# A change to a kernel

A Trainium2 kernel in raw Bass. Each change is traced through the code before it is run; then its result is given, and at the end why.

## The inputs

From the reference program:

~~~python
kernel_name = 'mk_rec_standalone_d1_rec_r8_511c1a'
~~~

The reference program's inputs, by name, type and shape:

~~~text
r_x_dense: float32 [512, 13]
r_x_sparse: int32 [512, 26]
L0_rec_emb_tables: float32 [26, 6250, 64]
L0_rec_w1: float32 [2002, 2002]
L0_rec_b1: float32 [2002]
L0_rec_w2: float32 [2002, 1]
L0_rec_b2: float32 [1]
~~~

## The kernel

This version passes the check below.

~~~python
from contextlib import ExitStack
import concourse.bass as bass
from concourse import mybir
ALU = mybir.AluOpType
ACT = mybir.ActivationFunctionType
AX = mybir.AxisListType
F32 = mybir.dt.float32
F32R = mybir.dt.float32r
I32 = mybir.dt.int32
U32 = mybir.dt.uint32
P = 128
BATCH, DENSE, FIELDS, VOCAB, K = 512, 13, 26, 6250, 64
PAIRS = FIELDS * (FIELDS - 1) // 2
HID = DENSE + FIELDS * K + PAIRS
BT = BATCH // P
ZT = FIELDS // 2
ROWS_G = FIELDS * FIELDS
HALF = FIELDS // 2
BLOCK_A = [9, 9, 7]
INNER = [n * HALF for n in BLOCK_A]
IT = len(BLOCK_A)
NT = ZT + IT
INNER_AT = [0, 0, DENSE]
ONES_AT = DENSE + INNER[-1]
KROWS = [P] * ZT + INNER[:-1] + [ONES_AT + 1]
CHUNKS = [[(0, 502), (502, 500)], [(1002, 500), (1502, 500)]]
HALF_AT = [0, 1002]
HALF_W = [1002, 1000]
HW = max(HALF_W)
RAW = 5
HL = 5
GROUPS = P // 4
PER_BANK = 4
ROUNDS = GROUPS // PER_BANK
AUX = 6
LEAD = 3
WARM = 20
FETCH = 14
PIECES = ([(0, t, h) for t in range(ZT) for h in (0, 1)]
          + [(0, t, h) for h in (1, 0) for t in range(ZT, NT)]
          + [(1, t, 1) for t in range(NT)] + [(2, t, 0) for t in range(NT)])
PIECE = {key: n for n, key in enumerate(PIECES)}
CELLS = {(0, 0): {0: 0, 1: 4}, (0, 1): {0: 2},
         (1, 1): {1: 0, 2: 2, 3: 4},
         (2, 0): {2: 0, 3: 2}}
RINGED = [n for n, (ph, t, h) in enumerate(PIECES) if t < ZT]
def products(ph, t):
    return [("product", PIECE[ph, t, h], bt) for h in ((0, 1) if ph == 0 else (2 - ph,)) for bt in CELLS[ph, h]]
def inner_products(ph, h, bt):
    return [("product", PIECE[ph, t, h], bt) for t in range(ZT, NT)]
def mixed(a, b):
    out = []
    for n in range(max(len(a), len(b))):
        out += a[n:n + 1] + b[n:n + 1]
    return out
def make_steps():
    def gram(bt):
        return [("gram", bt, rnd) for rnd in range(ROUNDS)]
    todo = [("transpose", 0, 0)]
    for t in range(ZT - 1):
        p = products(0, t)
        todo += p[:-1] + [("transpose", 0, t + 1)] + p[-1:]
    p = products(0, ZT - 1)
    todo += gram(0) + [("bounce", 0)] + gram(1) + [("bounce", 1), ("constants",)] + p[:2] + [("inner", 0)] + p[2:]
    todo += inner_products(0, 1, 0)
    todo += mixed(inner_products(0, 0, 0), [("transpose", 1, 0), ("inner", 1)])
    todo += mixed(inner_products(0, 0, 1), [("transpose", 1, t) for t in (1, 2, 3)])
    for t in range(ZT - 4):
        p = products(1, t)
        todo += p[:-1] + [("transpose", 1, t + 4)] + p[-1:]
    p = [s for t in range(ZT - 4, ZT) for s in products(1, t)]
    for bt in (2, 3):
        g = gram(bt)
        for n in range(0, ROUNDS, 2):
            todo += [p.pop(0)] + g[n:n + 2]
        todo += [("bounce", bt)]
    todo += p[:4] + [("inner", 2)] + p[4:]
    todo += inner_products(1, 1, 1) + inner_products(1, 1, 2) + [("inner", 3)] + inner_products(1, 1, 3)
    todo += [s for t in range(NT) for s in products(2, t)]
    steps, begun, split, loaded = [], 1 - LEAD, 0, 0
    left = [len(CELLS[ph, h]) for ph, t, h in PIECES]
    bounced = 0
    for step in todo:
        if step[0] == "product":
            begun = max(begun, step[1])
        while True:
            if (split < min(begun + LEAD, len(PIECES) - 1) + 1 and (split < HL or left[split - HL] == 0)
                    and (bounced >= 2 or split not in INNER_FIRST)
                    and (split not in RINGED or RINGED.index(split) < loaded)):
                steps.append(("split", split))
                split += 1
            elif (loaded < len(RINGED) and RINGED[loaded] <= begun + FETCH
                  and (loaded < RAW or RINGED[loaded - RAW] < split)):
                steps.append(("load", loaded))
                loaded += 1
            else:
                break
        steps.append(step)
        if step[0] == "product":
            left[step[1]] -= 1
        bounced += step[0] == "bounce"
    return steps
INNER_FIRST = [n for n, (ph, t, h) in enumerate(PIECES) if ph == 0 and t >= ZT]
STEPS = make_steps()
PRODUCTS = [s[1:] for s in STEPS if s[0] == "product"]
TRANSPOSES = [s[1:] for s in STEPS if s[0] == "transpose"]
SPLITS = [s for s in STEPS if s[0] in ("transpose", "inner")]
GRAMS = [s[1:] for s in STEPS if s[0] == "gram"]
AUX_USES = [[s for s in STEPS if s[0] in ("transpose", "gram") and s[2] % 2 == b] for b in range(2)]
COMPLETE = {}
for _k, (_n, _bt) in enumerate(PRODUCTS):
    if PIECES[_n][1] == NT - 1:
        COMPLETE[_k] = (PIECES[_n][0], CELLS[PIECES[_n][0], PIECES[_n][2]][_bt])
DRAINS = list(COMPLETE.values())
def split_count(bt, t):
    return SPLITS.index(("transpose", bt // 2, t) if t < ZT else ("inner", bt)) + 1
def transposed_count(pair, t):
    return TRANSPOSES.index((pair, t)) + 1
def gram_count(bt, rnd):
    return GRAMS.index((bt, rnd)) + 1
def products_through(n):
    return max(k for k, p in enumerate(PRODUCTS) if p[0] == n) + 1
def build(nc, x_dense, x_sparse, emb, w1, b1, w2, b2, w_rows, out, gram_dram):
    with ExitStack() as ctx:
        def sb(name, shape, dt):
            return ctx.enter_context(nc.sbuf_tensor(name, shape, dt))
        def sem(name):
            return ctx.enter_context(nc.semaphore(name))
        x_idx = sb("x_idx", [P, BT, FIELDS], I32)
        field_base = sb("field_base", [P, BT, FIELDS], I32)
        wrap = sb("wrap", [P, BT, FIELDS], F32)
        wrapped = sb("wrapped", [P, BT, FIELDS], F32)
        clamped = sb("clamped", [P, BT, FIELDS], F32)
        row_idx = sb("row_idx", [P, BT, FIELDS], U32)
        w_row_idx = sb("w_row_idx", [P, IT], U32)
        dense = sb("dense", [P, BT, DENSE], F32)
        ones = sb("ones", [P, P], F32)
        ident = sb("ident", [P, P], F32)
        E = sb("E", [P, ZT, 2, 2, K], F32)
        ET = sb("ET", [P, GROUPS, 4, 32], F32)
        G = sb("G", [P, FIELDS, P], F32)
        x_in = sb("x_in", [P, BT, IT, P], F32)
        x_hi = sb("x_hi", [P, NT, BATCH], F32R)
        x_lo = sb("x_lo", [P, NT, BATCH], F32R)
        w_raw = sb("w_raw", [P, RAW, HW], F32)
        w_in = sb("w_in", [P, IT, HID], F32)
        w_hi = sb("w_hi", [P, HL, HW], F32R)
        w_lo = sb("w_lo", [P, HL, HW], F32R)
        w2_all = sb("w2_all", [P, HID], F32)
        b2_all = sb("b2_all", [P, 1], F32)
        parts = sb("parts", [P, BT, 4], F32)
        logit = sb("logit", [P, BT], F32)
        result = sb("result", [P, BT], F32)
        bank = [ctx.enter_context(nc.psum_tensor(f"bank{n}", [P, 512], F32)) for n in range(8)]
        idx_landed = sem("idx_landed")
        base_ready = sem("base_ready")
        idx_step = sem("idx_step")
        idx_ready = sem("idx_ready")
        w_row_idx_landed = sem("w_row_idx_landed")
        bias_landed = sem("bias_landed")
        consts_landed = sem("consts_landed")
        dense_landed = sem("dense_landed")
        ones_ready = sem("ones_ready")
        ident_ready = sem("ident_ready")
        et_pad_ready = sem("et_pad_ready")
        ones_row_ready = sem("ones_row_ready")
        w_in_landed = sem("w_in_landed")
        e_landed = [sem(f"e_landed{t}") for t in range(ZT)]
        w_landed = [sem(f"w_landed{n}") for n in range(RAW)]
        dense_transposed = sem("dense_transposed")
        dense_copied = sem("dense_copied")
        e_transposed = sem("e_transposed")
        et0_ready = sem("et0_ready")
        et1_ready = sem("et1_ready")
        x_hi_ready = sem("x_hi_ready")
        x_split = sem("x_split")
        w_hi_ready = sem("w_hi_ready")
        w_split = sem("w_split")
        products_done = sem("products_done")
        drained = sem("drained")
        gram_done = sem("gram_done")
        g_copied_act = sem("g_copied_act")
        g_copied_dve = sem("g_copied_dve")
        g_stored = sem("g_stored")
        x_in_landed = [sem(f"x_in_landed{bt}") for bt in range(BT)]
        logit_ready = sem("logit_ready")
        result_ready = sem("result_ready")
        out_stored = sem("out_stored")
        emb_rows = emb.rearrange("f v k -> (f v) k")
        z_rows = w1[DENSE:DENSE + FIELDS * K, :].rearrange("(t p) n -> t p n", p=P)
        def w_source(n):
            ph, t, h = PIECES[n]
            if t < ZT:
                return w_raw[0:P, RINGED.index(n) % RAW, 0:HALF_W[h]]
            return w_in[0:KROWS[t], t - ZT, HALF_AT[h]:HALF_AT[h] + HALF_W[h]]
        def w_parts(n):
            ph, t, h = PIECES[n]
            return (w_hi[0:KROWS[t], n % HL, 0:HALF_W[h]], w_lo[0:KROWS[t], n % HL, 0:HALF_W[h]])
        def x_parts(pair, t):
            b = slice(2 * pair * P, (2 * pair + 2) * P)
            return x_hi[:, t, b], x_lo[:, t, b]
        INNER_PARTS = [(KROWS[ZT], slice(0, IT - 1)), (KROWS[NT - 1], slice(IT - 1, IT))]
        def x_inner_parts(bt, rows, tiles):
            b = slice(bt * P, (bt + 1) * P)
            return [x[0:rows, ZT + tiles.start:ZT + tiles.stop, b] for x in (x_hi, x_lo)]
        def et_view(src, r, f):
            return src[64 * f:64 * f + 64, r * P:(r + 1) * P].rearrange("k (s g) -> k s g", s=4)
        def et_place(r, t, f):
            return ET[64 * r:64 * r + 64, :, :, 2 * t + f].rearrange("k g s -> k s g")
        def gram_view(src, s):
            v = src[32 * s:32 * s + FIELDS, 0:PER_BANK * 4 * FIELDS]
            return v.rearrange("i (g s j) -> i g s j", g=PER_BANK, s=4)[:, :, s, :]
        def gram_place(r, s, rnd):
            v = G[32 * r:32 * r + FIELDS, :, 32 * s + PER_BANK * rnd:32 * s + PER_BANK * (rnd + 1)]
            return v.rearrange("i j g -> i g j")
        block = ctx.enter_context(nc.Block())
        @block.sync
        def _(sp):
            sp.dma_start(x_idx[:], x_sparse.rearrange("(p t) f -> p t f", t=BT)).then_inc(idx_landed, 16)
            for step in STEPS:
                if step[0] == "load":
                    m = step[1]
                    ph, t, h = PIECES[RINGED[m]]
                    if m == 4:
                        sp.wait_ge(e_landed[0], 64)
                    if m >= RAW:
                        sp.wait_ge(w_split, RINGED[m - RAW] + 1)
                    sp.dma_start(w_source(RINGED[m]), z_rows[t, :, HALF_AT[h]:HALF_AT[h] + HALF_W[h]])\
                      .then_inc(w_landed[m % RAW], 16)
                    if m == RAW - 1:
                        sp.dma_start(w_in[ONES_AT:ONES_AT + 1, IT - 1, :], b1.rearrange("(a n) -> a n", a=1))\
                          .then_inc(bias_landed, 16)
                if step[0] == "constants":
                    sp.dma_start(w2_all[:], w2.rearrange("n o -> (o n)").partition_broadcast(P))\
                      .then_inc(consts_landed, 16)
                    sp.dma_start(b2_all[:], b2.partition_broadcast(P)).then_inc(consts_landed, 16)
                if step[0] == "bounce":
                    bt = step[1]
                    r = bt % 2
                    sp.wait_ge(g_copied_act, gram_count(bt, ROUNDS - 1))
                    sp.wait_ge(g_copied_dve, gram_count(bt, ROUNDS - 1))
                    sp.dma_start(gram_dram[bt].rearrange("(i j) b -> i j b", i=FIELDS), G[32 * r:32 * r + FIELDS])\
                      .then_inc(g_stored, 16)
                    sp.wait_ge(g_stored, 16 * (bt + 1))
                    if bt == 0:
                        sp.wait_ge(ones_row_ready, 1)
                    a0 = 0
                    for m, n in enumerate(BLOCK_A):
                        flat = gram_dram[bt, (FIELDS + 1) * a0:(FIELDS + 1) * (a0 + n), :]
                        sp.dma_start(x_in[INNER_AT[m]:INNER_AT[m] + INNER[m], bt, m, :],
                                     flat.rearrange("(a d) b -> a d b", a=n)[:, 1:1 + HALF, :])\
                          .then_inc(x_in_landed[bt], 16)
                        a0 += n
            sp.wait_ge(result_ready, 1)
            sp.dma_start(out.rearrange("(p t) o -> p (t o)", t=BT), result[:]).then_inc(out_stored, 16)
            sp.wait_ge(out_stored, 16)
        @block.gpsimd
        def _(pool):
            nc.gpsimd.iota(field_base[:], [[0, BT], [VOCAB, FIELDS]], base=0, channel_multiplier=0)\
              .then_inc(base_ready, 1)
            nc.gpsimd.memset(ones[:], 1.0).then_inc(ones_ready, 1)
            nc.gpsimd.memset(ET[:, :, :, FIELDS:32], 0.0).then_inc(et_pad_ready, 1)
            pool.wait_ge(ones_ready, 1)
            nc.gpsimd.affine_select(out=ident[:], in_=ones[:], compare_op=ALU.is_equal, fill=0.0, base=0,
                                    pattern=[[-1, P]], channel_multiplier=1).then_inc(ident_ready, 1)
            pool.wait_ge(idx_ready, 1)
            for pair in range(2):
                for t in range(ZT):
                    if pair == 1:
                        pool.wait_ge(e_transposed, transposed_count(0, t))
                    for r in range(2):
                        for f in range(2):
                            at = row_idx[:, 2 * pair + r, 2 * t + f:2 * t + f + 1]
                            nc.gpsimd.indirect_dma_start(
                                out=E[:, t, r, f, :], out_offset=None, in_=emb_rows,
                                in_offset=bass.IndirectOffsetOnAxis(ap=at, axis=0)).then_inc(e_landed[t], 16)
                if pair == 0:
                    pool.wait_ge(w_row_idx_landed, 16)
                    for m in range(IT):
                        n = INNER_AT[m] + INNER[m]
                        nc.gpsimd.indirect_dma_start(
                            out=w_in[0:n, m, :], out_offset=None, in_=w1,
                            in_offset=bass.IndirectOffsetOnAxis(ap=w_row_idx[0:n, m:m + 1], axis=0))\
                          .then_inc(w_in_landed, 16)
        @block.scalar
        def _(act):
            act.dma_start(dense[:], x_dense.rearrange("(p t) d -> p t d", t=BT))\
               .then_inc(dense_landed, 16)
            act.dma_start(w_row_idx[:], w_rows).then_inc(w_row_idx_landed, 16)
            act.wait_ge(dense_transposed, 1)
            nc.scalar.copy(x_in[0:DENSE, :, IT - 1, :],
                           bank[AUX][0:DENSE, :].rearrange("p (a b) -> p a b", a=BT)).then_inc(dense_copied, 1)
            for step in STEPS:
                if step[0] == "split":
                    n = step[1]
                    if PIECES[n][1] < ZT:
                        m = RINGED.index(n)
                        act.wait_ge(w_landed[m % RAW], 16 * (m // RAW + 1))
                    else:
                        act.wait_ge(w_in_landed, 16 * IT)
                        act.wait_ge(bias_landed, 16)
                    if n >= HL:
                        act.wait_ge(products_done, products_through(n - HL))
                    nc.scalar.copy(w_parts(n)[0], w_source(n)).then_inc(w_hi_ready, 1)
                if step[0] == "transpose":
                    pair, t = step[1:]
                    src = bank[AUX + t % 2]
                    act.wait_ge(e_transposed, transposed_count(pair, t))
                    nc.scalar.copy(x_parts(pair, t)[0], src[:, 0:2 * P]).then_inc(x_hi_ready, 1)
                    if pair == 1:
                        act.wait_ge(gram_done, gram_count(1, ROUNDS - 1))
                    for r in ((0,), (0, 1))[pair]:
                        for f in range(2):
                            last = nc.scalar.copy(et_place(r, t, f), et_view(src, r, f))
                    last.then_inc(et0_ready, 1)
                if step[0] == "gram":
                    bt, rnd = step[1:]
                    act.wait_ge(gram_done, gram_count(bt, rnd))
                    if bt >= 2:
                        act.wait_ge(g_stored, 16 * (bt - 1))
                    for s in (0, 1):
                        last = nc.scalar.copy(gram_place(bt % 2, s, rnd), gram_view(bank[AUX + rnd % 2], s))
                    last.then_inc(g_copied_act, 1)
                if step[0] == "inner":
                    bt = step[1]
                    act.wait_ge(x_in_landed[bt], 16 * IT)
                    if bt == 0:
                        act.wait_ge(dense_copied, 1)
                        act.wait_ge(ones_row_ready, 1)
                    for rows, tiles in INNER_PARTS:
                        last = nc.scalar.copy(x_inner_parts(bt, rows, tiles)[0], x_in[0:rows, bt, tiles, :])
                    last.then_inc(x_hi_ready, 1)
            act.wait_ge(logit_ready, 1)
            act.wait_ge(consts_landed, 32)
            nc.scalar.activation(result[:], logit[:], ACT.Sigmoid, bias=b2_all[:, 0:1]).then_inc(result_ready, 1)
        @block.vector
        def _(dve):
            dve.wait_ge(idx_landed, 16)
            nc.vector.tensor_scalar(wrap[:], x_idx[:], 0.0, float(VOCAB), ALU.is_lt, ALU.mult).then_inc(idx_step, 1)
            dve.wait_ge(idx_step, 1)
            nc.vector.tensor_tensor(wrapped[:], x_idx[:], wrap[:], ALU.add).then_inc(idx_step, 1)
            dve.wait_ge(idx_step, 2)
            nc.vector.tensor_scalar(clamped[:], wrapped[:], 0.0, float(VOCAB - 1), ALU.max, ALU.min)\
              .then_inc(idx_step, 1)
            dve.wait_ge(idx_step, 3)
            dve.wait_ge(base_ready, 1)
            nc.vector.tensor_tensor(row_idx[:], clamped[:], field_base[:], ALU.add).then_inc(idx_ready, 1)
            nc.vector.memset(x_in[96:ONES_AT + 1, :, IT - 1, :], 1.0).then_inc(ones_row_ready, 1)
            for step in STEPS:
                if step[0] == "split":
                    n = step[1]
                    dve.wait_ge(w_hi_ready, n + 1)
                    hi, lo = w_parts(n)
                    nc.vector.tensor_tensor(lo, w_source(n), hi.bitcast(F32), ALU.subtract).then_inc(w_split, 1)
                if step[0] == "transpose":
                    pair, t = step[1:]
                    dve.wait_ge(x_hi_ready, SPLITS.index(step) + 1)
                    dve.wait_ge(et0_ready, transposed_count(pair, t))
                    hi, lo = x_parts(pair, t)
                    nc.vector.tensor_tensor(lo, bank[AUX + t % 2][:, 0:2 * P], hi.bitcast(F32), ALU.subtract)\
                      .then_inc(x_split, 1)
                    if pair == 0:
                        for f in range(2):
                            last = nc.vector.tensor_copy(et_place(1, t, f), et_view(bank[AUX + t % 2], 1, f))
                        last.then_inc(et1_ready, 1)
                if step[0] == "gram":
                    bt, rnd = step[1:]
                    dve.wait_ge(gram_done, gram_count(bt, rnd))
                    if bt >= 2:
                        dve.wait_ge(g_stored, 16 * (bt - 1))
                    for s in (2, 3):
                        last = nc.vector.tensor_copy(gram_place(bt % 2, s, rnd), gram_view(bank[AUX + rnd % 2], s))
                    last.then_inc(g_copied_dve, 1)
                if step[0] == "inner":
                    bt = step[1]
                    dve.wait_ge(x_hi_ready, SPLITS.index(step) + 1)
                    for rows, tiles in INNER_PARTS:
                        hi, lo = x_inner_parts(bt, rows, tiles)
                        last = nc.vector.tensor_tensor(lo, x_in[0:rows, bt, tiles, :], hi.bitcast(F32), ALU.subtract)
                    last.then_inc(x_split, 1)
                if step[0] == "product" and PIECES[step[1]][1] == NT - 1:
                    n, bt = step[1:]
                    ph, t, h = PIECES[n]
                    if (ph, CELLS[ph, h][bt]) == DRAINS[0]:
                        dve.wait_ge(consts_landed, 32)
                    dve.wait_ge(products_done, PRODUCTS.index((n, bt)) + 1)
                    for q, (at, width) in enumerate(CHUNKS[h]):
                        cell = bank[CELLS[ph, h][bt] + q][:, 0:width]
                        nc.vector.scalar_tensor_tensor(
                            out=cell, in0=cell, scalar=0.0, in1=w2_all[:, at:at + width], op0=ALU.max,
                            op1=ALU.mult, accum_out=parts[:, bt, 2 * h + q:2 * h + q + 1]).then_inc(drained, 1)
            dve.wait_ge(drained, 2 * len(DRAINS))
            nc.vector.tensor_reduce(logit[:], parts[:], AX.X, ALU.add).then_inc(logit_ready, 1)
        @block.tensor
        def _(pe):
            pe.wait_ge(ident_ready, 1)
            pe.wait_ge(dense_landed, 16)
            for bt in range(BT):
                last = nc.tensor.transpose(bank[AUX][0:DENSE, bt * P:(bt + 1) * P], dense[:, bt, :], ident[:])
            last.then_inc(dense_transposed, 1)
            for n in range(WARM):
                nc.tensor.matmul(bank[0][:, 0:P], ident[:], ones[:], start=True, stop=True)
            def wait_aux(step):
                uses = AUX_USES[step[2] % 2]
                n = uses.index(step)
                if n == 0:
                    if step[2] % 2 == 0:
                        pe.wait_ge(dense_copied, 1)
                elif uses[n - 1][0] == "transpose":
                    pair, t = uses[n - 1][1:]
                    if pair == 0:
                        pe.wait_ge(et1_ready, transposed_count(pair, t))
                    else:
                        pe.wait_ge(x_split, split_count(2 * pair, t))
                else:
                    pe.wait_ge(g_copied_act, gram_count(*uses[n - 1][1:]))
                    pe.wait_ge(g_copied_dve, gram_count(*uses[n - 1][1:]))
            for step in STEPS:
                if step[0] == "transpose":
                    pair, t = step[1:]
                    pe.wait_ge(e_landed[t], 64 * (pair + 1))
                    wait_aux(step)
                    for r in range(2):
                        last = nc.tensor.transpose(bank[AUX + t % 2][:, r * P:(r + 1) * P],
                                                   E[:, t, r, :, :].rearrange("p f k -> p (f k)"), ident[:])
                    last.then_inc(e_transposed, 1)
                if step[0] == "gram":
                    bt, rnd = step[1:]
                    r = bt % 2
                    wait_aux(step)
                    if rnd == 0:
                        if bt == 1:
                            pe.wait_ge(et1_ready, ZT)
                        else:
                            pe.wait_ge(et0_ready, ZT * (bt // 2 + 1))
                        if bt == 0:
                            pe.wait_ge(et_pad_ready, 1)
                    for q in range(PER_BANK):
                        e = ET[64 * r:64 * r + 64, PER_BANK * rnd + q]
                        last = nc.tensor.matmul(
                            bank[AUX + rnd % 2][:, q * 4 * FIELDS:(q + 1) * 4 * FIELDS],
                            e.rearrange("k s f -> k (s f)"), e[:, :, 0:FIELDS], start=True, stop=True)
                    last.then_inc(gram_done, 1)
                if step[0] == "product":
                    n, bt = step[1:]
                    ph, t, h = PIECES[n]
                    b0 = CELLS[ph, h][bt]
                    pe.wait_ge(w_split, n + 1)
                    pe.wait_ge(x_split, split_count(bt, t))
                    if t == 0 and ph > 0:
                        pe.wait_ge(drained, 2 * (DRAINS.index((ph - 1, b0)) + 1))
                    hi, lo = w_parts(n)
                    xh = x_hi[0:KROWS[t], t, bt * P:(bt + 1) * P]
                    xl = x_lo[0:KROWS[t], t, bt * P:(bt + 1) * P]
                    for m, (x, w) in enumerate(((xh, hi), (xh, lo), (xl, hi))):
                        for q, (at, width) in enumerate(CHUNKS[h]):
                            cols = slice(at - HALF_AT[h], at - HALF_AT[h] + width)
                            last = nc.tensor.matmul(bank[b0 + q][:, 0:width], x, w[:, cols],
                                                    start=(t == 0 and m == 0), stop=(t == NT - 1 and m == 2))
                    last.then_inc(products_done, 1)
def kernel(r_x_dense, r_x_sparse, L0_rec_emb_tables, L0_rec_w1, L0_rec_b1, L0_rec_w2, L0_rec_b2):
    import numpy as np
    import concourse.bacc as bacc
    from concourse.bass_utils import run_bass_kernel_spmd
    triu = {}
    for i in range(FIELDS):
        for j in range(i + 1, FIELDS):
            triu[i, j] = DENSE + FIELDS * K + len(triu)
    w_rows = np.zeros((P, IT), np.uint32)
    w_rows[0:DENSE, IT - 1] = np.arange(DENSE)
    a0 = 0
    for m, n in enumerate(BLOCK_A):
        for a in range(n):
            for d in range(HALF):
                i, j = divmod((FIELDS + 1) * (a0 + a) + d + 1, FIELDS)
                w_rows[INNER_AT[m] + a * HALF + d, m] = triu[min(i, j), max(i, j)]
        a0 += n
    arrays = {
        "x_dense": np.ascontiguousarray(r_x_dense), "x_sparse": np.ascontiguousarray(r_x_sparse),
        "emb": np.ascontiguousarray(L0_rec_emb_tables), "w1": np.ascontiguousarray(L0_rec_w1),
        "b1": np.ascontiguousarray(L0_rec_b1), "w2": np.ascontiguousarray(L0_rec_w2),
        "b2": np.ascontiguousarray(L0_rec_b2), "w_rows": w_rows,
    }
    nc = bacc.Bacc("TRN2", target_bir_lowering=False, num_devices=1)
    args = [nc.dram_tensor(name, a.shape, mybir.dt.from_np(a.dtype), kind="ExternalInput").ap()
            for name, a in arrays.items()]
    out = nc.dram_tensor("out", (BATCH, 1), F32, kind="ExternalOutput").ap()
    gram_dram = nc.dram_tensor("gram_dram", (BT, ROWS_G, P), F32, kind="Internal").ap()
    build(nc, *args, out, gram_dram)
    return run_bass_kernel_spmd(nc, [arrays], core_ids=[0]).results[0]["out"]
~~~

## The check

Each version is built for the chip and then run in the instruction-level simulator with its race detector on. The run must end, and the outputs must be finite and agree with the reference within bounds. A version can fail by a data race, a semaphore race, a deadlock, NaN or inf, wrong values, a read of memory that it has not written, or a refusal by the build. The simulator fills memory that was never written with NaN and refuses most reads of bytes that still belong to an earlier tile.

## Change 1, to the kernel above

~~~diff
--- before.py
+++ after.py
@@ -63,8 +63,8 @@
     p = products(0, ZT - 1)
     todo += gram(0) + [("bounce", 0)] + gram(1) + [("bounce", 1), ("constants",)] + p[:2] + [("inner", 0)] + p[2:]
     todo += inner_products(0, 1, 0)
-    todo += mixed(inner_products(0, 0, 0), [("transpose", 1, 0), ("inner", 1)])
-    todo += mixed(inner_products(0, 0, 1), [("transpose", 1, t) for t in (1, 2, 3)])
+    todo += inner_products(0, 0, 0) + [("inner", 1)]
+    todo += mixed(inner_products(0, 0, 1), [("transpose", 1, t) for t in range(3)]) + [("transpose", 1, 3)]
     for t in range(ZT - 4):
         p = products(1, t)
         todo += p[:-1] + [("transpose", 1, t + 4)] + p[-1:]
@@ -112,6 +112,7 @@
     if PIECES[_n][1] == NT - 1:
         COMPLETE[_k] = (PIECES[_n][0], CELLS[PIECES[_n][0], PIECES[_n][2]][_bt])
 DRAINS = list(COMPLETE.values())
+FIRST_TILE_DONE = max(k for k, p in enumerate(PRODUCTS) if p[1] == 0) + 1
 def split_count(bt, t):
     return SPLITS.index(("transpose", bt // 2, t) if t < ZT else ("inner", bt)) + 1
 def transposed_count(pair, t):
@@ -137,11 +138,10 @@
         ones = sb("ones", [P, P], F32)
         ident = sb("ident", [P, P], F32)
         E = sb("E", [P, ZT, 2, 2, K], F32)
-        ET = sb("ET", [P, GROUPS, 4, 32], F32)
+        ET_hi = sb("ET_hi", [P, GROUPS, 4, 32], F32R)
         G = sb("G", [P, FIELDS, P], F32)
         x_in = sb("x_in", [P, BT, IT, P], F32)
-        x_hi = sb("x_hi", [P, NT, BATCH], F32R)
-        x_lo = sb("x_lo", [P, NT, BATCH], F32R)
+        x = sb("x", [P, BT, 2, NT, P], F32R)
         w_raw = sb("w_raw", [P, RAW, HW], F32)
         w_in = sb("w_in", [P, IT, HID], F32)
         w_hi = sb("w_hi", [P, HL, HW], F32R)
@@ -170,6 +170,7 @@
         dense_transposed = sem("dense_transposed")
         dense_copied = sem("dense_copied")
         e_transposed = sem("e_transposed")
+        bank_read = sem("bank_read")
         et0_ready = sem("et0_ready")
         et1_ready = sem("et1_ready")
         x_hi_ready = sem("x_hi_ready")
@@ -197,16 +198,18 @@
             ph, t, h = PIECES[n]
             return (w_hi[0:KROWS[t], n % HL, 0:HALF_W[h]], w_lo[0:KROWS[t], n % HL, 0:HALF_W[h]])
         def x_parts(pair, t):
-            b = slice(2 * pair * P, (2 * pair + 2) * P)
-            return x_hi[:, t, b], x_lo[:, t, b]
+            return [x[:, 2 * pair:2 * pair + 2, part, t, :] for part in range(2)]
+        ET_lo = [x[:, bt].rearrange("p a t b -> p (a t b)").rearrange("p (g s f) -> p g s f", g=GROUPS, s=4)
+                 for bt in (BT - 1, 0)]
         INNER_PARTS = [(KROWS[ZT], slice(0, IT - 1)), (KROWS[NT - 1], slice(IT - 1, IT))]
         def x_inner_parts(bt, rows, tiles):
-            b = slice(bt * P, (bt + 1) * P)
-            return [x[0:rows, ZT + tiles.start:ZT + tiles.stop, b] for x in (x_hi, x_lo)]
+            return [x[0:rows, bt, part, ZT + tiles.start:ZT + tiles.stop, :] for part in range(2)]
         def et_view(src, r, f):
             return src[64 * f:64 * f + 64, r * P:(r + 1) * P].rearrange("k (s g) -> k s g", s=4)
-        def et_place(r, t, f):
-            return ET[64 * r:64 * r + 64, :, :, 2 * t + f].rearrange("k g s -> k s g")
+        def et_lo_view(pair, r, t, f):
+            return x[64 * f:64 * f + 64, 2 * pair + r, 1, t, :].bitcast(F32).rearrange("k (s g) -> k s g", s=4)
+        def et_place(et, r, t, f):
+            return et[64 * r:64 * r + 64, :, :, 2 * t + f].rearrange("k g s -> k s g")
         def gram_view(src, s):
             v = src[32 * s:32 * s + FIELDS, 0:PER_BANK * 4 * FIELDS]
             return v.rearrange("i (g s j) -> i g s j", g=PER_BANK, s=4)[:, :, s, :]
@@ -259,7 +262,9 @@
             nc.gpsimd.iota(field_base[:], [[0, BT], [VOCAB, FIELDS]], base=0, channel_multiplier=0)\
               .then_inc(base_ready, 1)
             nc.gpsimd.memset(ones[:], 1.0).then_inc(ones_ready, 1)
-            nc.gpsimd.memset(ET[:, :, :, FIELDS:32], 0.0).then_inc(et_pad_ready, 1)
+            nc.gpsimd.memset(ET_hi[:, :, :, FIELDS:32].bitcast(F32), 0.0).then_inc(et_pad_ready, 1)
+            nc.gpsimd.memset(ET_lo[0][:, :, :, FIELDS:32].bitcast(F32), 0.0).then_inc(et_pad_ready, 1)
+            nc.gpsimd.memset(x[96:P, 0, :, ZT:NT, :].bitcast(F32), 0.0).then_inc(et_pad_ready, 1)
             pool.wait_ge(ones_ready, 1)
             nc.gpsimd.affine_select(out=ident[:], in_=ones[:], compare_op=ALU.is_equal, fill=0.0, base=0,
                                     pattern=[[-1, P]], channel_multiplier=1).then_inc(ident_ready, 1)
@@ -309,9 +314,15 @@
                     nc.scalar.copy(x_parts(pair, t)[0], src[:, 0:2 * P]).then_inc(x_hi_ready, 1)
                     if pair == 1:
                         act.wait_ge(gram_done, gram_count(1, ROUNDS - 1))
+                        act.wait_ge(products_done, FIRST_TILE_DONE)
                     for r in ((0,), (0, 1))[pair]:
                         for f in range(2):
-                            last = nc.scalar.copy(et_place(r, t, f), et_view(src, r, f))
+                            last = nc.scalar.copy(et_place(ET_hi, r, t, f), et_view(src, r, f))
+                    last.then_inc(bank_read, 1)
+                    act.wait_ge(x_split, SPLITS.index(step) + 1)
+                    for r in range(2):
+                        for f in range(2):
+                            last = nc.scalar.copy(et_place(ET_lo[pair], r, t, f), et_lo_view(pair, r, t, f))
                     last.then_inc(et0_ready, 1)
                 if step[0] == "gram":
                     bt, rnd = step[1:]
@@ -325,6 +336,7 @@
                     bt = step[1]
                     act.wait_ge(x_in_landed[bt], 16 * IT)
                     if bt == 0:
+                        act.wait_ge(et_pad_ready, 3)
                         act.wait_ge(dense_copied, 1)
                         act.wait_ge(ones_row_ready, 1)
                     for rows, tiles in INNER_PARTS:
@@ -355,13 +367,13 @@
                 if step[0] == "transpose":
                     pair, t = step[1:]
                     dve.wait_ge(x_hi_ready, SPLITS.index(step) + 1)
-                    dve.wait_ge(et0_ready, transposed_count(pair, t))
+                    dve.wait_ge(bank_read, transposed_count(pair, t))
                     hi, lo = x_parts(pair, t)
                     nc.vector.tensor_tensor(lo, bank[AUX + t % 2][:, 0:2 * P], hi.bitcast(F32), ALU.subtract)\
                       .then_inc(x_split, 1)
                     if pair == 0:
                         for f in range(2):
-                            last = nc.vector.tensor_copy(et_place(1, t, f), et_view(bank[AUX + t % 2], 1, f))
+                            last = nc.vector.tensor_copy(et_place(ET_hi, 1, t, f), et_view(bank[AUX + t % 2], 1, f))
                         last.then_inc(et1_ready, 1)
                 if step[0] == "gram":
                     bt, rnd = step[1:]
@@ -429,17 +441,17 @@
                     r = bt % 2
                     wait_aux(step)
                     if rnd == 0:
+                        pe.wait_ge(et0_ready, ZT * (bt // 2 + 1))
+                        if bt == 0:
+                            pe.wait_ge(et_pad_ready, 3)
                         if bt == 1:
                             pe.wait_ge(et1_ready, ZT)
-                        else:
-                            pe.wait_ge(et0_ready, ZT * (bt // 2 + 1))
-                        if bt == 0:
-                            pe.wait_ge(et_pad_ready, 1)
                     for q in range(PER_BANK):
-                        e = ET[64 * r:64 * r + 64, PER_BANK * rnd + q]
-                        last = nc.tensor.matmul(
-                            bank[AUX + rnd % 2][:, q * 4 * FIELDS:(q + 1) * 4 * FIELDS],
-                            e.rearrange("k s f -> k (s f)"), e[:, :, 0:FIELDS], start=True, stop=True)
+                        hi, lo = (et[64 * r:64 * r + 64, PER_BANK * rnd + q] for et in (ET_hi, ET_lo[bt // 2]))
+                        for m, (a, b) in enumerate(((hi, hi), (hi, lo), (lo, hi))):
+                            last = nc.tensor.matmul(
+                                bank[AUX + rnd % 2][:, q * 4 * FIELDS:(q + 1) * 4 * FIELDS],
+                                a.rearrange("k s f -> k (s f)"), b[:, :, 0:FIELDS], start=(m == 0), stop=(m == 2))
                     last.then_inc(gram_done, 1)
                 if step[0] == "product":
                     n, bt = step[1:]
@@ -450,12 +462,11 @@
                     if t == 0 and ph > 0:
                         pe.wait_ge(drained, 2 * (DRAINS.index((ph - 1, b0)) + 1))
                     hi, lo = w_parts(n)
-                    xh = x_hi[0:KROWS[t], t, bt * P:(bt + 1) * P]
-                    xl = x_lo[0:KROWS[t], t, bt * P:(bt + 1) * P]
-                    for m, (x, w) in enumerate(((xh, hi), (xh, lo), (xl, hi))):
+                    x_hi, x_lo = (x[0:KROWS[t], bt, part, t, :] for part in range(2))
+                    for m, (a, w) in enumerate(((x_hi, hi), (x_hi, lo), (x_lo, hi))):
                         for q, (at, width) in enumerate(CHUNKS[h]):
                             cols = slice(at - HALF_AT[h], at - HALF_AT[h] + width)
-                            last = nc.tensor.matmul(bank[b0 + q][:, 0:width], x, w[:, cols],
+                            last = nc.tensor.matmul(bank[b0 + q][:, 0:width], a, w[:, cols],
                                                     start=(t == 0 and m == 0), stop=(t == NT - 1 and m == 2))
                     last.then_inc(products_done, 1)
 def kernel(r_x_dense, r_x_sparse, L0_rec_emb_tables, L0_rec_w1, L0_rec_b1, L0_rec_w2, L0_rec_b2):
~~~

### Trace

1. Hunks in order.
- `make_steps`: `("transpose", 1, 0)` moves from among `inner_products(0, 0, 0)` into `inner_products(0, 0, 1)`; `("inner", 1)` now precedes all pair-1 transposes.
- `FIRST_TILE_DONE`: count of the last product with bt 0.
- `ET` becomes `ET_hi` (F32R); `x_hi`, `x_lo` merge into `x` [P, 4, 2, 16, 128]; new semaphore `bank_read`.
- `ET_lo[0]` aliases `x[:, 3]`, `ET_lo[1]` aliases `x[:, 0]`; new `et_lo_view`.
- Pool: three memsets on `et_pad_ready`.
- ACT transpose: new waits, `bank_read`, four lo copies, `et0_ready` after them. ACT `inner` 0 waits `et_pad_ready` 3.
- DVE transpose waits `bank_read`.
- PE gram: three F32R matmuls per q; products read the new `x`.

2. Shapes and space. `x[:, bt]` holds 2·16·128 = 4096 elements per partition; `ET_lo` needs 32·4·32 = 4096. `x` is 64 KiB, equal to the two tensors it replaces; `ET_hi` equals `ET`. SBUF use is unchanged. `x_parts` is now [P, 2, 128] against a PSUM source [P, 256]: equal element counts in equal order (r, then column). Whether the builder demands equal ranks, the Trainium skill does not say.

3. Is `ET_lo[0]` written before gram 0 and 1 read it? Fields 26..31 on all partitions come from the Pool memset; `pe.wait_ge(et_pad_ready, 3)` covers it. Fields 2t, 2t+1 for t = 0..12, both r, come from ACT; `pe.wait_ge(et0_ready, 13)` covers them. ACT's source is written by DVE's subtract, and `act.wait_ge(x_split, SPLITS.index(step) + 1)` gives 1, 7, 13 for t = 0, 6, 12. `ET_hi` r = 1 comes from DVE under `et1_ready` 13. Covered.

4. Overwrite of `x[:, 3]` by pair 1. On ACT the transpose step runs in this order:
`act.wait_ge(e_transposed, ...)`, then `nc.scalar.copy(x_parts(pair, t)[0], ...)`, and only then `act.wait_ge(gram_done, gram_count(1, ROUNDS - 1))`.
The copy writes `x[:, 2:4, 0, t, :]`, bytes that gram 1 reads as `ET_lo[0]`, before the `gram_done` wait. Is it unordered? ACT's own earlier step `("gram", 1, 7)` already executed `act.wait_ge(gram_done, 16)`, and that step precedes every pair-1 transpose in `STEPS`. The Trainium skill, "PSUM — Partial Sum Buffer", states that the ScalarE queue is strict FIFO and that matmuls complete in program order, so 16 covers all gram reads. DVE has the same wait in its gram step. ACT's earlier writes to those bytes precede through `et0_ready` → gram → `gram_done`. Closed.

5. When does bt 0 stop being read? `CELLS`: phase 0 has bt 0 in both halves, `(1, 1)` holds bt 1, 2, 3, `(2, 0)` holds bt 2, 3. So bt 0 appears only in phase 0. Products: 13·3 = 39, then `inner_products(0, 1, 0)` 40..42, `inner_products(0, 0, 0)` 43..45. `FIRST_TILE_DONE` = 45. ACT waits `products_done` ≥ 45 before any write into `ET_lo[1]`. On PE those products come before transpose (1, 0), so the wait is met without a cycle. DVE's writes into `x[:, 0]` precede via `x_split` waits of the products; ACT's earlier reads of `x[:, 0, 1, t]` are on its own queue and completed under `et0_ready` 13.

6. The pad of `ET_lo[1]`. No memset clears fields 26..31 there. Gram 2 and 3 read all 32 fields as stationary operand at m = 2 (`a = lo`). Were those bytes written? Flat index g·128 + s·32 + f maps g to (part, t) = divmod(g, 16), column s·32 + f.
- t = 0..12: all 128 partitions written, both parts.
- t = 13, 14: `inner` writes rows 0..116 (`KROWS` 117).
- t = 15: rows 0..104 (`ONES_AT` = 13 + 91 = 104, so 105 rows).
- `memset(x[96:P, 0, :, ZT:NT, :])` covers rows 96..127 of t = 13..15.
Every byte is written and finite. Stale pad values only reach output partitions 32s + 26..31, and `gram_view` reads 32s..32s + 25. The moving operand uses `0:FIELDS`. No NaN and no wrong value follows.

7. Does that memset race with the `inner` 0 writes on rows 96..116? ACT has `act.wait_ge(et_pad_ready, 3)`. DVE's lo write waits `x_hi_ready` ≥ 14, incremented by ACT's copy after that wait. Ordered. `et_pad_ready` is only awaited at its full count 3.

8. Counts after the reorder. `SPLITS`: pair-0 transposes 1..13, inner 0 = 14, inner 1 = 15, transposes (1, 0..12) = 16..28, inner 2 = 29, inner 3 = 30. `x_hi_ready` and `x_split` each rise once per entry from one engine. `bank_read` rises once per transpose: 1..13, then 14..26, matching `transposed_count`. `et0_ready` still reaches 13 and 26.

9. Cycle? ACT transpose: hi copy, `bank_read`, wait `x_split`. DVE transpose waits `x_hi_ready` and `bank_read`, both issued before ACT blocks. DVE's earlier steps need earlier ACT, PE or SP steps of the same `STEPS` list, for instance the drain of product 45 before (1, 0). `inner_products(0, 0, 1)` need `x_split` 15 from inner 1, which is placed before them. Splits are placed by `left[split - HL] == 0`, recomputed for the new order. Every wait points backwards in `STEPS`, or within a step along PE → ACT → DVE → ACT.

10. PSUM banks 6 and 7. ACT reads the bank before `bank_read`; DVE reads after. ACT's lo copies touch SBUF only. `wait_aux` for the next use waits `et1_ready` (pair 0) or `x_split` (pair 1), both from DVE after `bank_read`. Transpose (1, 0) follows gram (1, 6) on bank 6 under both `g_copied` waits; (1, 2) follows (1, 0) under `x_split` 16. Gram (2, 0) follows (1, 12) under `x_split` 28.

11. Accumulation in gram. Four groups q share one bank at columns 0, 104, 208, 312. Each group runs m = 0, 1, 2 to its end before the next `start=True`. Clearing the written-bits leaves the finished data intact. All matmuls of one round share a row tile. hi·hi + hi·lo + lo·hi drops only lo·lo, as in the products.

12. Operand legality. ACT and DVE writing F32R already occurs for `x_lo` and `w_hi`; the memsets and `et_lo_view` use F32 views, all 4-byte aligned. New are F32R matmuls with K = 64, M = 128, N = 104, a strided moving operand and, for r = 1, start partition 64. Both operands start at the same partition and the output spans 128 partitions from 0. Whether F32R restricts row tiles or F32-typed producers, the Trainium skill does not say; this stays open. The Pool memset starts at partition 96 for 32 partitions.

13. Pair-1 overwrite of `ET_hi` waits `gram_done` 16. Phase 1 and 2 products read bt 1..3 only; `x[:, 3]` inner tiles are rewritten by inner 3 on the rows read.

14. Weighing. No certain fault was found. The riskiest new access is ACT's write into `ET_lo[1]` over `x[:, 0]`, closed by `act.wait_ge(products_done, FIRST_TILE_DONE)`; the read of its pad is closed by the third memset. The residual risk is a build refusal of the F32R gram matmuls or the rank mismatch, ahead of any race. The forecast is a pass.

Verdict before the run: it passes the check (chance of passing: 66 in 100).

### Result

The version failed with a data race.

~~~text
RaceCondition: Serialization hazard (Pool instruction with Q7 core 6 writing SBUF partitions 96-111 then Pool instruction with Q7 core 0 writing SBUF partitions 96-111): the earlier instruction is Pool instruction #9 and engine Pool is only synchronized with Pool instructions through #4 when the current instruction issues; two Q7 cores both reading, or both writing, the same 16 SBUF partitions at the same time can corrupt data and hang the Pool engine (seen on trn2 hardware). Make the Pool engine wait for the earlier instruction's completion before it issues the current one.
Earlier instruction:
I-193 :  PL Memset out=[dt.float32@x_set+12314:[[16384, 128], [32, 128], [1, 6]]] mode=Const constant=0  update:S[et_pad_ready]++1
Current instruction:
I-194 :  PL Memset out=[dt.float32@x_set+1574528:[[16384, 32], [2048, 2], [1, 384]]] mode=Const constant=0  update:S[et_pad_ready]++1
~~~

## Trying a fix

The message names two Pool memsets. I-193 (#9) clears fields 26..31 of `ET_lo[0]` on 128 partitions, so Q7 core 6 writes 96-111. I-194 is the added `nc.gpsimd.memset(x[96:P, 0, :, ZT:NT, :].bitcast(F32), 0.0)`. Its cores are counted from start partition 96, so core 0 writes 96-111. No Pool wait lies between them, and an increment of `et_pad_ready` orders nothing by itself. The same slip follows next: the `affine_select` writes `ident` on all partitions, core 6 again on 96-111, and waits only for `ones_ready`. A repair must give each partition one core, or wait both before and after the short memset. Starting it at partition 0 closes both places with one line and adds no wait.

~~~diff
--- before.py
+++ after.py
@@ -265,5 +265,5 @@
             nc.gpsimd.memset(ET_hi[:, :, :, FIELDS:32].bitcast(F32), 0.0).then_inc(et_pad_ready, 1)
             nc.gpsimd.memset(ET_lo[0][:, :, :, FIELDS:32].bitcast(F32), 0.0).then_inc(et_pad_ready, 1)
-            nc.gpsimd.memset(x[96:P, 0, :, ZT:NT, :].bitcast(F32), 0.0).then_inc(et_pad_ready, 1)
+            nc.gpsimd.memset(x[:, 0, :, ZT:NT, :].bitcast(F32), 0.0).then_inc(et_pad_ready, 1)
             pool.wait_ge(ones_ready, 1)
             nc.gpsimd.affine_select(out=ident[:], in_=ones[:], compare_op=ALU.is_equal, fill=0.0, base=0,
~~~

With all 128 partitions named, core 6 serves 96-111 in each of these Pool instructions, so neither neighbour of the memset conflicts. The memset now also clears rows 0..95 that inner 0 fills. ACT waits for `et_pad_ready` 3 before that copy, and DVE follows through `x_hi_ready`, so no new race appears. Counts and space stay the same. The remaining risk is a fault hidden behind this one, in the aliased `ET_lo` or the F32R gram matmuls; the recount finds none. Chance of passing: 86 in 100.

The patched version passed the check.

The run confirms that the fault is gone and that the `ET_lo` aliasing and the F32R gram matmuls also pass; the patched version was not run on a chip. It cures the fault without a new wait and keeps the whole change. In exchange the memset writes rows 0..95 of the bt 0 inner tiles, which inner 0 writes again. The message named one pair; that `affine_select` would be refused next was not tested alone. The two repairs that the try lists are not the only ones: an engine other than Pool could also clear those rows, with its own ordering before the readers.

## Why change 1 failed

The deciding rule comes from the message: two Q7 cores must not both read, or both write, the same 16 partitions at once. Here both write. It goes by partitions, so disjoint bytes (`x[:, 3]` against `x[:, 0]`) do not help. The Trainium skill, "GPSIMD Engine Reference", agrees that consecutive Pool instructions are no barrier between cores.

The passing kernel also had unwaited Pool memsets, but all spanned 128 partitions from 0, so each core kept its own rows. The message says that such an overlap can corrupt data and hang the Pool engine, as seen on trn2 hardware; the failing version was not run on a chip.

The trace in hindsight. Step 12 reached the line and stopped: "The Pool memset starts at partition 96 for 32 partitions." It recorded the fact without asking which Q7 cores serve those partitions or what ran just before and just after on Pool. Step 7 tested the same memset only against ACT and DVE ("Does that memset race with the `inner` 0 writes"). Neither step compared it with its Pool neighbours. Step 14 then wrote "No certain fault was found" and forecast a pass, which was wrong. The unchecked assumption was that program order, or disjoint bytes, makes back-to-back Pool writes safe.

The printed code showed the signs. In the failing version this is the only Pool instruction that does not start at partition 0, and no `pool.wait_ge` stands between it and the 128-partition memset before it. The passing kernel's own memset from partition 96, `x_in[96:ONES_AT + 1, ...]`, runs on DVE.

The counts in steps 5 and 8, on which the order of the overwrites rests, recount correctly. The F32R gram matmuls and the rank mismatch named as residual risks in step 14 remain in the patched version and were accepted.

To carry over. When a change adds or moves a GPSIMD compute instruction, count the Q7 cores from the start partition of each operand. If two such instructions have different cores both reading, or both writing, the same 16 partitions, check for a completion wait on the Pool engine between them, even if the bytes are disjoint.
